# A change to a kernel

A Trainium2 kernel in raw Bass. Each change is traced through the code before it is run; then its result is given, and at the end why.

## The inputs

From the reference program:

~~~python
kernel_name = 'mk_gnn_preln_d2_gnn_r32_1e99b1'
~~~

The reference program's inputs, by name, type and shape:

~~~text
x: float32 [50000, 128]
src: int32 [25000]
dst: int32 [25000]
L0_gnn_W0: float32 [128, 128]
L0_gnn_b0: float32 [128]
L0_gnn_cw0: float32 [4]
L0_gnn_cb0: float32 [1]
L0_gnn_a0: float32 [1]
L0_gnn_g0: float32 [128]
L0_gnn_be0: float32 [128]
L0_gnn_blank0: float32 [128]
L0_gnn_W1: float32 [128, 128]
L0_gnn_b1: float32 [128]
L0_gnn_cw1: float32 [4]
L0_gnn_cb1: float32 [1]
L0_gnn_a1: float32 [1]
L0_gnn_g1: float32 [128]
L0_gnn_be1: float32 [128]
L0_gnn_blank1: float32 [128]
L1_gnn_W_msg: float32 [128, 128]
L1_gnn_b_msg: float32 [128]
L1_gnn_W_ih: float32 [384, 128]
L1_gnn_W_hh: float32 [384, 128]
L1_gnn_b_ih: float32 [384]
L1_gnn_b_hh: float32 [384]
~~~

## The kernel

This version passes the check below. Parts that the changes do not touch are left out, as marked.

~~~python
from contextlib import ExitStack
import concourse.bass as bass
from concourse import mybir
F32 = mybir.dt.float32
BF16 = mybir.dt.bfloat16
I32 = mybir.dt.int32
ALU = mybir.AluOpType
ACT = mybir.ActivationFunctionType
AX = mybir.AxisListType
P = 128
N, D, E = 50000, 128, 25000
LO, HI = 128, 392
NPAD = LO * HI
EC = 196
EPAD = P * EC
EREM = E - (P - 1) * EC
RT = 8
NCH = NPAD // (P * RT)
LASTP = (N - (NCH - 1) * P * RT) // RT
EQ = EC // NCH
# ... lines 21 to 51 left out
def chunk_loop(eng, body, n=NCH, steps=None, per=0, peel=2):
    for i in range(peel):
        body(i, i % 2, i // 2)
    def both(k):
        body(2 * k + peel, 0, k + peel // 2)
        body(2 * k + peel + 1, 1, k + peel // 2)
    engine_loop(eng, (n - peel) // 2, both, steps, 2 * per)
    if n % 2:
        body(n - 1, 0, n // 2)
def two_halves(eng, first, second, half=EPAD // CW, tail=0):
    for c in range(3):
        first(c, c % 2, c // 2)
    def a(k):
        first(2 * k + 3, 1, k + 1)
        first(2 * k + 4, 0, k + 2)
    engine_loop(eng, half // 2 - 1, a)
    second(half, 1, half // 2)
    def b(k):
        second(2 * k + half + 1, 0, k + (half + 1) // 2)
        second(2 * k + half + 2, 1, k + (half + 1) // 2)
    engine_loop(eng, (half - tail) // 2, b)
    for c in range(2 * half - tail, 2 * half):
        second(c, c % 2, c // 2)
def behind(par, use, lag):
    return (par - lag) % 2, use - (lag + 1 - par) // 2
def need(eng, sem, value):
    if not (isinstance(value, int) and value <= 0):
        eng.wait_ge(sem, value)
def build(nc, x, src, dst, conv, gru, out, upto=99):
    ctx = ExitStack()
    def sb(name, shape, dt=F32, c=ctx):
        return c.enter_context(nc.sbuf_tensor(name, shape, dt))
    def pb(name, shape, dt=F32, c=ctx):
        return c.enter_context(nc.psum_tensor(name, shape, dt))
    def sem(name):
        return ctx.enter_context(nc.semaphore(name))
    def dram(name, shape, dt=F32):
        return nc.dram_tensor(name, shape, dt).ap()
    h_tab = [dram("h0_tab", (NPAD, D)), dram("h1_tab", (NPAD, D))]
    o_tab = [dram("o0_tab", (NPAD, D)), dram("o1_tab", (NPAD, D))]
    x2_tab = dram("x2_tab", (NPAD, IDW))
    ht_tab = dram("ht_tab", (D, NPAD))
    msg_tab = [dram("msg0_tab", (NPAD, D)), dram("msg1_tab", (NPAD, D))]
    node_tab = dram("node_tab", (NPAD, 2), I32)
    sort_tab = dram("sort_tab", (EPAD, 2), I32)
    with ctx:
        ident = sb("ident", [P, P])
        identb = sb("identb", [P, P], BF16)
        ones = sb("ones", [P, P])
        ones_last = sb("ones_last", [P, P])
        later = sb("later", [P, P])
# ... lines 103 to 133 left out
        with c1:
# ... lines 135 to 147 left out
            def _(sp):
                sp.wait_ge(s_ms, 2)
                m = (P - 1) * EC
                for t, s, o in ((edge_src, src, 0), (edge_dst, dst, 1)):
# ... lines 152 to 157 left out
                loads.append(sp.dma_start(edge_dst[1:P, 0:1], dst[0:m].rearrange("(p j) -> p j", j=EC)[:, EC - 1:EC],
                                          allow_slow_non_contiguous=True))
                for i in range(2):
                    W, b, cw, cb, a, g, be, bl = conv[i]
# ... lines 162 to 218 left out
                for i in range(2):
                    st.mark(nc.vector.tensor_tensor(blank_p[i][:], pbl[i][:], bb[i][:], ALU.add))
                st.wait()
                for i in range(2):
                    st.mark(nc.vector.tensor_scalar(blank_o[i][:], blank_p[i][:], cwb[i][:, 0:1], cbb[i][:, 0:1],
                                                    ALU.mult, ALU.add))
                for m in range(1, 4):
                    st.wait()
                    for i in range(2):
                        st.mark(nc.vector.scalar_tensor_tensor(blank_o[i][:], blank_p[i][:], cwb[i][:, m:m + 1],
                                                               blank_o[i][:], ALU.mult, ALU.add))
                st.wait()
                for i in range(2):
                    st.mark(nc.vector.tensor_copy(filled[i][:].rearrange("p (t f) -> p t f", f=D),
                                                  blank_o[i][:].unsqueeze(1).to_broadcast([P, RT, D])))
                st.wait()
            @block.tensor
            def _(pe):
                pe.wait_ge(s_dv, 11)
                for i in range(2):
                    nc.tensor.matmul(pbl[i][:], blw[i][:], wt[i][:], start=True, stop=True).then_inc(s_pe, 1)
        if upto <= 1:
            return
        s_fill = sem("s2_fill")
        s_xin = [sem("s2_x0"), sem("s2_x1")]
        s_xfree = [sem("s2_xf0"), sem("s2_xf1")]
        s_pad = sem("s2_pad")
        s_stat = sem("s2_stat")
        s_root = sem("s2_root")
        s_cols = sem("s2_cols")
        s_rows = sem("s2_rows")
        s_hout = [sem("s2_h0"), sem("s2_h1")]
        s_dv2 = sem("s2_dve")
        s_tick = sem("s2_tick")
        s_all = sem("s2_allsrc")
        s_dig = sem("s2_digits")
        s_stage = sem("s2_stage")
        s_low = sem("s2_low")
        s_hot = sem("s2_hot")
        s_hotT = sem("s2_hotT")
        s_hotc = sem("s2_hotc")
        s_cnt = sem("s2_cnt")
        s_run = sem("s2_run")
        s_look = sem("s2_look")
        s_red = sem("s2_red")
        cnt_lo = sb("cnt_lo", [P, EQ, HI])
        c2 = ExitStack()
        with c2:
# ... lines 267 to 277 left out
            hot_lo = sb("hot_lo", [P, 2, EQ, P], BF16, c2)
            hot_hi = sb("hot_hi", [P, 2, EQ, HI], BF16, c2)
            dig = sb("dig", [P, 2, EQ], F32, c2)
# ... lines 281 to 283 left out
            before = sb("before", [P, EC], F32, c2)
            sums = sb("sums", [P, 2, EQ], F32, c2)
# ... lines 286 to 289 left out
            psL = [pb(f"psL{i}", [P, HI], F32, c2) for i in range(EQ)]
            block = c2.enter_context(nc.Block())
            DV = 2 * RT + 4 + EQ
            @block.sync
            def _(sp):
                sp.wait_ge(s_pad, 1)
                sp.dma_start(allsrc[:, 0:E], src.partition_broadcast(P)).then_inc(s_all, 16)
                xf = x[0:(NCH - 1) * P * RT, :].rearrange("(c p t) f -> c p t f", p=P, t=RT)
# ... lines 298 to 305 left out
                chunk_loop(sp, load, NCH - 1)
                sp.wait_ge(s_xfree[0], NCH // 2 + 1)
                sp.wait_ge(s_pad, 2)
                sp.dma_start(xb[0][0:LASTP], x[(NCH - 1) * P * RT:N, :].rearrange("(p t) f -> p t f", t=RT)
                             ).then_inc(s_xin[0], 16)
                for q in range(2):
                    sp.dma_start(of[q][NCH - 1], filled[q][:]).then_inc(s_fill, 16)
                sp.wait_ge(s_fill, 16 * 2 * NCH)
            @block.gpsimd
            def _(pool):
                nc.gpsimd.memset(allsrc[:, E:EPAD], NPAD).then_inc(s_pad, 1)
                pool.wait_ge(s_dig, 1)
                pool.sem_inc(s_tick, 1)
                def chunk(i, par, use):
                    pool.wait_ge(s_red, EQ * i)
                    pool.sem_inc(s_tick, 1)
                    nc.gpsimd.tensor_copy(dig[:, par, :], hif[:, bass.ds(EQ * i, EQ)]).then_inc(s_stage, 1)
                    pool.wait_ge(s_stage, i + 1)
                    pool.sem_inc(s_tick, 1)
                    for q in range(EQ):
                        nc.gpsimd.tensor_scalar(hot_hi[:, par, q, :], iota_w[:], dig[:, par, q:q + 1], None,
                                                ALU.is_equal).then_inc(s_hot, 1)
                chunk_loop(pool, chunk)
                pool.wait_ge(s_hot, EC)
                pool.wait_ge(s_xfree[0], NCH // 2 + 1)
                nc.gpsimd.memset(xb[0][96:P], 0.0).then_inc(s_pad, 1)
            @block.vector
            def _(dve):
                st = Steps(dve, s_dv2)
                ev = allsrc[:, :].rearrange("p (q j) -> p q j", j=EC)
                st.mark(nc.vector.memset(cnt_lo[:, 0], 0.0))
                st.mark(nc.vector.tensor_copy(srcf[:], edge_src[:, 0:EC]))
                st.mark(nc.vector.tensor_scalar(tmpi[:], edge_src[:, 0:EC], LO - 1, None, ALU.bitwise_and))
                st.wait()
                st.mark(nc.vector.tensor_copy(lof[:], tmpi[:]))
                st.wait()
                st.mark(nc.vector.tensor_scalar(tmpi[:], edge_src[:, 0:EC], 7, None, ALU.logical_shift_right))
                st.wait()
                st.mark(nc.vector.tensor_copy(hif[:], tmpi[:]))
                st.mark(nc.vector.tensor_scalar(earlier[:], iota_w[:, 0:P], iota_p[:, 0:1], None, ALU.is_lt))
                st.wait()
                dve.sem_inc(s_dig, 1)
                dve.sem_inc(s_run, 1)
                dve.sem_inc(s_red, EQ)
                dve.wait_ge(s_all, 16)
                def reduce(i, par):
                    for q in range(EQ):
                        dve.wait_ge(s_look, EQ * i + q + 1)
                        dve.wait_ge(s_red, EQ * i + q + EQ - 1)
                        nc.vector.tensor_tensor_reduce(
                            out=junk2[:, q % 2], in0=psL[q][:], in1=hot_hi[:, par, q, :], scale=1.0, scalar=0.0,
                            op0=ALU.mult, op1=ALU.add, accum_out=sums[:, 0, q:q + 1]).then_inc(s_red, 1)
# ... lines 358 to 365 stand in the diff
                                                ).then_inc(s_low, 1)
                    dve.wait_ge(s_xin[par], 16 * (use + 1))
                    for t in range(RT):
                        st.mark(nc.vector.bn_stats(stats[:, t, :], xb[par][:, t, :]))
                    for q in range(EQ):
                        if q >= 2:
                            dve.wait_ge(s_dv2, st.here() - 1)
                        st.mark(nc.vector.scalar_tensor_tensor(
                            junk[:, q % 2], ev[:, :, bass.ds(EQ * i + q, 1)].rearrange("p q j -> p (q j)"),
                            srcf[:, bass.ds(EQ * i + q, 1)], earlier[:], ALU.is_equal, ALU.mult,
                            accum_out=sums[:, 1, q:q + 1]))
                    dve.wait_ge(s_dv2, st.here() - EQ)
                    dve.sem_inc(s_tick, 1)
                    for t in range(RT):
                        st.mark(nc.vector.bn_aggr(mv[:, par, t, :], stats[:, t, :]))
# ... lines 381 to 386 stand in the diff
                    st.mark(nc.vector.scalar_tensor_tensor(cols[:, par, 1, :], mv[:, par, :, 0], -1.0,
                                                           cols[:, par, 0, :], ALU.mult, ALU.mult))
                    st.wait()
                    dve.sem_inc(s_cols, 1)
                chunk_loop(dve, chunk, NCH, st, DV)
                reduce(NCH - 2, 1)
                st.wait()
                reduce(NCH - 1, 0)
                st.wait()
                st.mark(nc.vector.tensor_tensor(occ[:], within[:], before[:], ALU.add))
                st.wait()
            @block.tensor
            def _(pe):
                def column(j, q, par, start=False):
                    pe.wait_ge(s_low, j + 1)
                    pe.wait_ge(s_hot, j + 1)
                    pe.wait_ge(s_hotc, j)
                    nc.tensor.transpose(psT[:], hot_lo[:, par, q, :], identb[:]).then_inc(s_hotT, 1)
                    pe.wait_ge(s_run, j + 1)
                    nc.tensor.matmul(psC[:], hot_lo[:, par, q, :], hot_hi[:, par, q, :], start=start, stop=True,
                                     skip_group_check=True).then_inc(s_cnt, 1)
                    if not start:
                        look_up(j - 1, (q - 1) % EQ)
# ... lines 410 to 414 left out
                def chunk(i, par, use):
                    for q in range(EQ):
                        column(EQ * i + q, q, par, isinstance(i, int) and i == q == 0)
                chunk_loop(pe, chunk)
                look_up(EC - 1, EQ - 1)
            @block.scalar
            def _(act):
# ... lines 422 to 424 left out
                def column(j, q):
                    act.wait_ge(s_hotT, j + 1)
                    nc.scalar.activation(hotT[:, q % 2, :], psT[:], ACT.Copy).then_inc(s_hotc, 1)
                    act.wait_ge(s_cnt, j + 1)
                    nc.scalar.activation(cnt_lo[:, (q + 1) % EQ, :], psC[:], ACT.Copy).then_inc(s_run, 1)
                def chunk(i, par, use):
                    act.wait_ge(s_stat, i + 1)
                    nc.scalar.activation(root[:, par], mv[:, par, :, 1], ACT.Sqrt, bias=epsc[:, 0:1]
                                         ).then_inc(s_root, 1)
                    if not isinstance(i, int) or i:
                        for q in range(EQ):
                            column(EQ * (i - 1) + q, q)
                    act.wait_ge(s_cols, i + 1)
                    need(act, s_hout[par], 16 * use)
                    for t in range(RT):
                        nc.scalar.activation(hb[par][:, t, :], xb[par][:, t, :], ACT.Relu,
                                             bias=cols[:, par, 1, t:t + 1], scale=cols[:, par, 0, t:t + 1]
                                             ).then_inc(s_rows, 1)
                    act.wait_ge(s_rows, RT * (i + 1))
                    act.sem_inc(s_xfree[par], 1)
                    act.dma_start(hf[bass.ds(i, 1)].rearrange("c p n -> (c p) n"),
                                  hb[par][:].rearrange("p t f -> p (t f)")).then_inc(s_hout[par], 16)
                chunk_loop(act, chunk)
                for q in range(EQ):
                    column(EQ * (NCH - 1) + q, q)
                act.wait_ge(s_hout[0], 16 * (NCH // 2 + 1))
                act.wait_ge(s_hout[1], 16 * (NCH // 2))
        if upto <= 2:
            return
        s_dv3 = sem("s3_dve")
        s_pe3 = sem("s3_pe")
        s_out3 = sem("s3_out")
        node_look = sb("node_look", [P, HI, 2], I32)
        pay0 = sb("pay0", [P, EC, 2], I32)
        c3 = ExitStack()
        with c3:
            has = sb("has", [P, HI], F32, c3)
            ones_w = sb("ones_w", [P, HI], F32, c3)
            upto_hi = sb("upto_hi", [P, 2, HI], F32, c3)
            rank = sb("rank", [P, 2, HI], F32, c3)
            late = sb("late", [P, HI], F32, c3)
            ps = [pb(f"ps3_{i}", [P, HI], F32, c3) for i in range(4)]
            block = c3.enter_context(nc.Block())
            @block.vector
            def _(dve):
                st = Steps(dve, s_dv3)
                st.mark(nc.vector.tensor_scalar(has[:], cnt_lo[:, 0], 0.0, None, ALU.is_gt))
                st.mark(nc.vector.memset(ones_w[:], 1.0))
                st.mark(nc.vector.memset(pay0[:, :, 0], 0))
                st.mark(nc.vector.memset(pay0[:, :, 1], -FAR))
                st.mark(nc.vector.tensor_scalar(late[:], iota_w[:], float(LO), iota_p[:, 0:1], ALU.mult, ALU.add))
# ... lines 476 to 496 left out
                st.wait()
                st.mark(nc.vector.tensor_scalar(rank[:, 1], rank[:, 1], float(EPAD), None, ALU.add))
                st.wait()
                st.mark(nc.vector.tensor_tensor(rank[:, 1], rank[:, 1], late[:], ALU.add))
                st.wait()
                st.mark(nc.vector.tensor_copy(node_look[:, :, 0], rank[:, 0]))
                st.mark(nc.vector.tensor_copy(node_look[:, :, 1], rank[:, 1]))
                st.mark(nc.vector.tensor_copy(node_pos[:], rank[:, 1]))
                st.wait()
            @block.tensor
            def _(pe):
                pe.wait_ge(s_dv3, 1)
                for q, m in enumerate((cnt_lo[:, 0], has[:])):
                    nc.tensor.matmul(ps[2 * q][:], ones[:], m, start=True, stop=True).then_inc(s_pe3, 1)
                    nc.tensor.matmul(ps[2 * q + 1][:], later[:], m, start=True, stop=True).then_inc(s_pe3, 1)
            @block.sync
            def _(sp):
                sp.wait_ge(s_dv3, 5)
                sp.dma_start(sort_tab.rearrange("(p j) w -> p j w", j=EC), pay0[:]).then_inc(s_out3, 16)
                sp.wait_ge(s_dv3, 22)
                sp.dma_start(node_tab.rearrange("(p j) w -> p j w", j=HI), node_look[:]).then_inc(s_out3, 16)
                sp.wait_ge(s_out3, 32)
        if upto <= 3:
            return
        def pool_columns(pool, name, cbuf, table, idx, cols, scatter):
            s_cp = sem(name + "_cp")
            s_dma = [sem(name + "_d0"), sem(name + "_d1")]
            s_tk = sem(name + "_tk")
            ib = sb(name + "_ib", [P, 2, JG], I32, cbuf)
            rb = sb(name + "_rb", [P, 2, JG, 2], I32, cbuf)
            st = Steps(pool, s_cp)
            def group(i, par, use):
                pool.wait_ge(s_dma[par], 16 * JG * use)
                if not scatter:
                    take(i - 2, par)
                st.mark(nc.gpsimd.tensor_copy(ib[:, par], idx[:, bass.ds(JG * i, JG)]))
                if scatter:
                    st.mark(nc.gpsimd.tensor_copy(rb[:, par], cols[:, bass.ds(JG * i, JG), :]))
                st.wait()
                pool.sem_inc(s_tk, 1)
                issue(par)
            def take(i, par):
                st.mark(nc.gpsimd.tensor_copy(cols[:, bass.ds(JG * i, JG), :], rb[:, par]))
                st.wait()
            def issue(par):
                for q in range(JG):
# ... lines 543 to 565 left out
        def convolve(layer):
# ... lines 567 to 579 left out
            with c:
# ... lines 581 to 594 left out
                def _(pool):
# ... lines 596 to 610 left out
                    def scatter(i, par, use):
                        need(pool, s_sc[par], 16 * JG * use)
# ... lines 613 to 621 left out
                    def group(i, par, use):
                        gather(i, par)
                        if not isinstance(i, int) or i:
                            scatter(i - 1, 1 - par, use + par - 1)
                    chunk_loop(pool, group, NG, st, 2)
# ... lines 627 to 630 left out
                def _(act):
                    act.sem_inc(s_halo, 2)
                    bl = blank_p[layer][:].unsqueeze(1)
                    def group(i, par, use):
# ... lines 635 to 641 left out
                        if not isinstance(i, int) or i:
# ... lines 643 to 646 left out
                    chunk_loop(act, group, NG)
                @block.vector
                def _(dve):
# ... lines 650 to 654 left out
                    def group(i, par, use):
# ... lines 656 to 669 left out
                        need(dve, s_sc[par], 16 * JG * use)
# ... lines 671 to 693 left out
                    chunk_loop(dve, group, NG, st, group_marks)
        def statistics(layer, pool_work=None):
# ... lines 696 to 704 left out
            with c:
# ... lines 706 to 717 left out
                def _(sp):
# ... lines 719 to 723 left out
                    chunk_loop(sp, load)
# ... lines 725 to 729 left out
                def _(dve):
                    st = Steps(dve, s_dv)
                    def chunk(i, par, use):
                        dve.wait_ge(s_in[par], 32 * (use + 1))
                        nc.vector.scalar_tensor_tensor(ob[par][:], hb[par][:], ab[layer][:, 0:1], ob[par][:],
                                                       ALU.mult, ALU.add).then_inc(s_u, 1)
                    chunk_loop(dve, chunk)
                    dve.wait_ge(s_pe, NCH)
# ... lines 738 to 759 left out
                def _(act):
                    def chunk(i, par, use):
                        act.wait_ge(s_u, i + 1)
                        act.wait_ge(s_fr[par], use + 1)
                        nc.scalar.activation(sq[par][:], ob[par][:], ACT.Square).then_inc(s_q, 1)
                    chunk_loop(act, chunk)
# ... lines 766 to 768 left out
                def _(pe):
                    for par in range(2):
                        pe.sem_inc(s_fr[par], 1)
                    def chunk(i, par, use):
                        first, last = (isinstance(i, int) and i == v for v in (0, NCH - 1))
                        w = ones_last if last else ones
                        for t, s, ps in ((ob, s_u, psU), (sq, s_q, psQ)):
                            pe.wait_ge(s, i + 1)
                            for q in range(2):
                                ins = nc.tensor.matmul(ps[:], w[:], t[par][:, 512 * q:512 * (q + 1)],
                                                       start=first and q == 0, stop=last and q == 1,
                                                       skip_group_check=True)
                        ins.then_inc(s_pe, 1)
                        pe.wait_ge(s_pe, i + 1)
                        pe.sem_inc(s_fr[par], 1)
                    chunk_loop(pe, chunk)
        bn_s = [sb(f"bn_s{i}", [P, D]) for i in range(2)]
        bn_t = [sb(f"bn_t{i}", [P, D]) for i in range(2)]
        def apply0(pool_work):
# ... lines 788 to 792 left out
            with c:
# ... lines 794 to 798 left out
                def _(sp):
                    def load(i, par, use):
                        need(sp, s_out[par], 16 * use)
# ... lines 802 to 804 left out
                    chunk_loop(sp, load)
# ... lines 806 to 809 left out
                def _(act):
# ... lines 811 to 814 left out
                    chunk_loop(act, store)
                    act.wait_ge(s_out[0], 16 * (NCH // 2 + 1))
                    act.wait_ge(s_out[1], 16 * (NCH // 2))
                @block.vector
                def _(dve):
# ... lines 820 to 822 left out
                    def chunk(i, par, use):
                        dve.wait_ge(s_in[par], 32 * (use + 1))
                        normalise(nc, st, hb[par], ob[par][:], ab[0], sc, sh)
                        st.wait()
                        dve.sem_inc(s_r, 1)
                    chunk_loop(dve, chunk, NCH, st, 4)
        def apply1():
# ... lines 830 to 836 left out
            s_pad = sem("a1_pad")
            c = ExitStack()
            with c:
# ... lines 840 to 847 left out
                m = (NCH - 1) * P * RT
# ... lines 849 to 852 left out
                def _(sp):
                    def load(i, par, use):
                        last = isinstance(i, int) and i == NCH - 1
# ... lines 856 to 859 left out
                        if last:
                            sp.wait_ge(s_pad, 1)
# ... lines 862 to 864 left out
                    chunk_loop(sp, load)
                @block.vector
                def _(dve):
# ... lines 868 to 876 left out
                    def chunk(i, par, use):
                        last = isinstance(i, int) and i == NCH - 1
                        dve.wait_ge(s_in[par], 48 * (use + 1) + (16 if last else 0))
                        normalise(nc, st, hb[par], ob[par][:], ab[1], sc, sh)
                        need(dve, s_out[par], 16 * RT * use)
                        st.mark(nc.vector.tensor_copy(rb[par][:, :, D].bitcast(I32), number[:]))
                        st.wait()
                        st.mark(nc.vector.tensor_scalar(number[:], number[:], float(P * RT), None, ALU.add))
                        st.wait()
                        st.mark(nc.vector.tensor_tensor(rb[par][:, :, 0:D], ob[par][:], xb[par][:], ALU.add))
                        st.wait()
                        dve.sem_inc(s_r, 1)
                        dve.sem_inc(s_free, 1)
                    chunk_loop(dve, chunk, NCH, st, 7)
                @block.gpsimd
                def _(pool):
                    st = Steps(pool, s_cp)
                    def chunk(i, par, use):
                        if isinstance(i, int) and i == NCH - 1:
                            pool.wait_ge(s_free, NCH - 2 + 1)
                            nc.gpsimd.memset(xb[0][:], 0.0).then_inc(s_pad, 1)
                        need(pool, s_out[par], 16 * RT * use)
                        st.mark(nc.gpsimd.tensor_copy(pi[:, par], node_pos[:, bass.ds(RT * i, RT)]))
                        st.wait()
                        pool.wait_ge(s_r, i + 1)
                        pool.sem_inc(s_tk, 1)
                        for t in range(RT):
                            pool.indirect_dma_start(x2_tab, bass.IndirectOffsetOnAxis(ap=pi[:, par, t:t + 1], axis=0),
                                                    rb[par][:, t, :], None).then_inc(s_out[par], 16)
                    chunk_loop(pool, chunk, NCH, st, 1)
                    pool.wait_ge(s_out[0], 16 * RT * (NCH // 2 + 1))
                    pool.wait_ge(s_out[1], 16 * RT * (NCH // 2))
        convolve(0)
        if upto <= 4:
            return
        statistics(0, lambda pool, c: pool_columns(pool, "lks", c, node_tab, src_at, look, False))
        if upto <= 5:
            return
        apply0(lambda pool, c: pool_columns(pool, "lkd", c, node_tab, dst_at, pair, False))
        if upto <= 6:
            return
        s_dv4 = sem("s4_dve")
        c4 = ExitStack()
        with c4:
            pf = sb("pf", [P, EC], F32, c4)
            pi4 = sb("pi4", [P, EC], I32, c4)
            pj4 = sb("pj4", [P, EC], I32, c4)
            pg = sb("pg", [P, EC], F32, c4)
            ph = sb("ph", [P, EC], F32, c4)
            block = c4.enter_context(nc.Block())
            @block.vector
            def _(dve):
                st = Steps(dve, s_dv4)
                def do(ins):
                    st.mark(ins)
                    st.wait()
                do(nc.vector.tensor_copy(pf[:], look[:, :, 0]))
                do(nc.vector.tensor_tensor(pf[:], pf[:], occ[:], ALU.add))
                do(nc.vector.tensor_copy(pi4[:], pf[:]))
                do(nc.vector.tensor_scalar(pj4[:], pi4[:], P - 1, None, ALU.bitwise_and))
                do(nc.vector.tensor_copy(pg[:], pj4[:]))
                do(nc.vector.tensor_scalar(pj4[:], pi4[:], 7, None, ALU.logical_shift_right))
                do(nc.vector.tensor_copy(ph[:], pj4[:]))
                do(nc.vector.scalar_tensor_tensor(pf[:], pg[:], float(EC), ph[:], ALU.mult, ALU.add))
                do(nc.vector.tensor_copy(pg[:], edge_src[:, 0:EC]))
                do(nc.vector.tensor_scalar(pg[:], pg[:], float(NPAD), None, ALU.is_ge))
                do(nc.vector.scalar_tensor_tensor(sort_at[:], pg[:], float(FAR), pf[:], ALU.mult, ALU.add))
                do(nc.vector.tensor_copy(pair[:, :, 0], pair[:, :, 1]))
                do(nc.vector.tensor_copy(pair[:, :, 1], look[:, :, 1]))
        convolve(1)
        statistics(1, lambda pool, c: pool_columns(pool, "srt", c, sort_tab, sort_at, pair, True))
        if upto <= 7:
            return
        apply1()
        if upto <= 8:
            return
        W_msg, b_msg, W_ih, W_hh, b_ih, b_hh = gru
        wih = sb("wih", [P, 3 * D])
        whh = sb("whh", [P, 3 * D])
        wmsg = sb("wmsg", [P, D])
        bmsg = sb("bmsg", [P, D])
        bih = sb("bih", [P, 3])
        bhh = sb("bhh", [P, 3])
        brz = sb("brz", [P, 2])
        agg = sb("agg", [P, EPAD + CW])
        sorted_ = sb("sorted", [P, EC, 2], I32)
        base = sb("base", [1, EC], I32)
        lrank = sb("lrank", [P, EC])
        srow = sb("srow", [P, EC], I32)
        s_hst = [sem("g_hst0"), sem("g_hst1")]
        s_mst = [sem("g_mst0"), sem("g_mst1")]
        NPC = NPAD // CW
        NB = NPC // 2
        FIRST = [NB - NB // 2, NB // 2]
        TPC = CW // P
        x2v = x2_tab.rearrange("(c p t) w -> c p t w", p=P, t=TPC)
        htv = ht_tab.rearrange("f (c n) -> f c n", n=CW)
        msgv = [t.rearrange("(c p t) f -> c p (t f)", p=P, t=TPC) for t in msg_tab]
# ... lines 975 to 989 left out
        with c5:
# ... lines 991 to 1004 left out
            def _(sp):
# ... lines 1006 to 1012 left out
                def chunk(i, par, use):
                    need(sp, s_relu, 2 * TPC * (i - 1))
                    sp.dma_start(xb[par][:], x2v[bass.ds(2 * i, 2)].rearrange("c p t w -> p c t w")
                                 ).then_inc(s_xin[par], 16)
                    if not isinstance(i, int) or i >= 2:
                        store_h(i - 2, par)
                    if not isinstance(i, int) or i >= 3:
                        store_m(i - 3, 1 - par)
# ... lines 1021 to 1027 left out
                chunk_loop(sp, chunk, NB, peel=4)
# ... lines 1029 to 1040 left out
            def _(dve):
# ... lines 1042 to 1054 left out
                def evacuate(i, par, use, h):
                    dve.wait_ge(s_pm, 2 * i + h + 1)
                    need(dve, s_mst[par], 16 * use)
                    nc.vector.tensor_tensor(mb[par][:, h], psM[h][:], bmsg[:].unsqueeze(1).to_broadcast([P, TPC, D]),
                                            ALU.add).then_inc(s_me, 1)
                def chunk(i, par, use):
                    dve.wait_ge(s_xin[par], 16 * (use + 1))
                    for t in range(2 * TPC):
                        st.mark(nc.vector.bn_stats(stats[:, t, :], xb[par][:, t // TPC, t % TPC, 0:D]))
                    st.wait()
                    dve.sem_inc(s_tk, 1)
                    for t in range(2 * TPC):
                        st.mark(nc.vector.bn_aggr(mv[:, par, t, :], stats[:, t, :]))
                    st.wait()
                    dve.sem_inc(s_stat, 1)
                    dve.wait_ge(s_root, i + 1)
                    st.mark(nc.vector.reciprocal(cols[:, par, 0, :], root[:, par, :]))
                    st.wait()
                    st.mark(nc.vector.scalar_tensor_tensor(cols[:, par, 1, :], mv[:, par, :, 0], -1.0,
                                                           cols[:, par, 0, :], ALU.mult, ALU.mult))
                    st.wait()
                    dve.sem_inc(s_cols, 1)
                    if not isinstance(i, int) or i >= 2:
                        for h in range(2):
                            evacuate(i - 2, *behind(par, use, 2), h)
                chunk_loop(dve, chunk, NB, st, 4 * TPC + 2)
# ... lines 1081 to 1084 left out
            def _(act):
                def copy_state(i, par, use, h):
                    act.wait_ge(s_tr, TPC * (2 * i + h + 1))
                    need(act, s_hst[par], 16 * use)
                    need(act, s_pm, 2 * i + h - 3)
                    nc.scalar.activation(hT[par][:, h].rearrange("f (p t) -> f t p", t=TPC), psT[h][:], ACT.Copy
                                         ).then_inc(s_hT, 1)
                def chunk(i, par, use):
                    act.wait_ge(s_stat, i + 1)
                    nc.scalar.activation(root[:, par], mv[:, par, :, 1], ACT.Sqrt, bias=epsc[:, 0:1]
                                         ).then_inc(s_root, 1)
                    if not isinstance(i, int) or i >= 1:
                        for h in range(2):
                            copy_state(i - 1, *behind(par, use, 1), h)
                    act.wait_ge(s_cols, i + 1)
                    need(act, s_tr, 2 * TPC * (i - 1))
                    for t in range(2 * TPC):
                        nc.scalar.activation(rb[par][:, t // TPC, t % TPC, :], xb[par][:, t // TPC, t % TPC, 0:D],
                                             ACT.Relu, bias=cols[:, par, 1, t:t + 1], scale=cols[:, par, 0, t:t + 1]
                                             ).then_inc(s_relu, 1)
                chunk_loop(act, chunk, NB, peel=4)
# ... lines 1106 to 1108 left out
            def _(pe):
                pe.wait_ge(s_srt, 1)
                nc.tensor.matmul(psR[:], row0[:], rankf[:], start=True, stop=True).then_inc(s_srt, 1)
                pe.wait_ge(s_w, 16 * 7)
                def messages(i, par, h):
                    pe.wait_ge(s_hT, 2 * i + h + 1)
                    need(pe, s_me, 2 * i + h - 1)
                    for t in range(TPC):
                        ins = nc.tensor.matmul(psM[h][:, t, :], hT[par][:, h, t:CW:TPC], wmsg[:], start=True, stop=True)
                    ins.then_inc(s_pm, 1)
                def chunk(i, par, use):
                    for h in range(2):
                        pe.wait_ge(s_relu, TPC * (2 * i + h + 1))
                        need(pe, s_hT, 2 * i + h - 1)
                        for t in range(TPC):
                            nc.tensor.transpose(psT[h][:, t, :], rb[par][:, h, t, :], ident[:]).then_inc(s_tr, 1)
                    if not isinstance(i, int) or i >= 1:
                        for h in range(2):
                            messages(i - 1, 1 - par, h)
                chunk_loop(pe, chunk, NB)
                for h in range(2):
                    messages(NB - 1, 0, h)
        if upto <= 9:
            return
        HALF = NPC // 2
        TQ = EC // HALF
        s_hin = [sem("r_hin0"), sem("r_hin1")]
        s_g = [sem("r_g0"), sem("r_g1")]
        s_ib = sem("r_ib")
        s_clr = sem("r_clear")
        s_hn, s_pr, s_pz, s_pi = sem("r_hn"), sem("r_pr"), sem("r_pz"), sem("r_pi")
        s_r, s_z, s_n = sem("r_r"), sem("r_z"), sem("r_n")
        s_t1, s_t2 = sem("r_t1"), sem("r_t2")
        s_d1, s_d2, s_h = sem("r_d1"), sem("r_d2"), sem("r_h")
        s_di = sem("r_dist")
        s_sb, s_sel, s_ev = sem("r_sb"), sem("r_sel"), sem("r_ev")
        s_pm, s_me = sem("r_pm"), sem("r_me")
        s_x2 = [sem("r_x0"), sem("r_x1")]
        s_fin = [sem("r_fin0"), sem("r_fin1")]
        s_tk = sem("r_tick")
        c6 = ExitStack()
        with c6:
            hin = [sb(f"r_hin{i}", [P, CW], F32, c6) for i in range(2)]
            hnew = [sb(f"r_hnew{i}", [P, CW], F32, c6) for i in range(2)]
            rs = [sb(f"r_r{i}", [P, CW], F32, c6) for i in range(2)]
            zs = [sb(f"r_z{i}", [P, CW], F32, c6) for i in range(2)]
# ... lines 1155 to 1178 left out
            def _(sp):
                def step(s, src_m, dst_m, last):
# ... lines 1181 to 1188 left out
                    def load_x2(c, par, use):
                        need(sp, s_fin[par], 16 * TPC * use)
                        sp.dma_start(x2b[par][:], x2v[bass.ds(c, 1)].rearrange("c p t w -> (c p) t w")
                                     ).then_inc(s_x2[par], 16)
                    def chunk(c, par, use):
                        sp.wait_ge(s_d1, done + c + 1)
                        sp.sem_inc(s_tk, 1)
                        if not isinstance(c, int) or c < NPC - 2:
                            load(c + 2, par)
                        if not last:
                            sp.wait_ge(s_h, done + c + 3)
                            sp.dma_start(htv[:, bass.ds(c, 1), :].rearrange("f c n -> f (c n)"), hnew[par][:]
                                         ).then_inc(s_hst[par], 16)
                        if not isinstance(c, int) or c >= 1:
                            if not last:
                                store_m(c - 1, 1 - par)
                            elif not isinstance(c, int) or c < NPC - 1:
                                load_x2(c + 1, *behind(par, use, -1))
# ... lines 1207 to 1211 left out
                    two_halves(sp, chunk, chunk, tail=2)
# ... lines 1213 to 1219 left out
            def _(pool):
# ... lines 1221 to 1223 left out
                def step(s, src_m, dst_m, last):
# ... lines 1225 to 1247 left out
                    def first(c, par, use):
                        gather(c, par)
                        if last and not (isinstance(c, int) and c < 2):
# ... lines 1251 to 1264 left out
            def _(pe):
                def step(s, src_m, dst_m, last):
# ... lines 1267 to 1301 left out
                    def first(c, par, use):
                        gates(c, par, use, False)
                        if not (isinstance(c, int) and c == 0):
                            finish(c - 1, 1 - par)
                        tiles(c, par, use)
                    def second(c, par, use):
                        if isinstance(c, int) and c == HALF:
# ... lines 1309 to 1315 left out
            def _(act):
                act.sem_inc(s_r, 1)
                act.sem_inc(s_z, 1)
                def step(s, src_m, dst_m, last):
# ... lines 1320 to 1328 left out
                    def chunk(c, par, edges):
                        if not edges:
                            select(c)
                        act.wait_ge(s_pr, done + c + 1)
                        nc.scalar.activation(rs[par][:], psR[:], ACT.Sigmoid, bias=brz[:, 0:1]).then_inc(s_r, 1)
                        act.wait_ge(s_pz, done + c + 1)
                        act.wait_ge(s_d2, done + c)
                        nc.scalar.activation(zs[par][:], psZ[:], ACT.Sigmoid, bias=brz[:, 1:2]).then_inc(s_z, 1)
                        act.wait_ge(s_h, done + c + 1)
                        if edges:
                            act.wait_ge(s_t2, HALF * s + c - HALF + 2)
                        else:
                            act.wait_ge(s_t1, done + c + 3)
                        nc.scalar.activation(ns[par][:], ts[par][:], ACT.Tanh, bias=bih[:, 2:3]).then_inc(s_n, 1)
                    two_halves(act, lambda c, par, use: chunk(c, par, False), lambda c, par, use: chunk(c, par, True))
                steps(act, step)
            @block.vector
            def _(dve):
# ... lines 1347 to 1354 left out
                def step(s, src_m, dst_m, last):
# ... lines 1356 to 1368 left out
                    def evacuate(c, par, use):
                        dve.wait_ge(s_pm, done + c + 1)
                        if last:
                            dve.wait_ge(s_x2[par], 16 * (use + 1))
                            need(dve, s_fin[par], 16 * TPC * use)
# ... lines 1374 to 1403 left out
                    def first(c, par, use):
                        if isinstance(c, int) and c == 0:
# ... lines 1406 to 1408 left out
                        if isinstance(c, int) and c == 1:
                            dve.wait_ge(s_clr, chunks + 1)
                        update(c - 1, *behind(par, use, 1), (lambda: add(c - 1, 0, at), lambda: add(c - 1, 1, at)))
                        if not isinstance(c, int) or c >= 2:
# ... lines 1413 to 1416 left out
                    def second(c, par, use):
                        if isinstance(c, int) and c == HALF:
# ... lines 1419 to 1440 left out
_CONV = ["W", "b", "cw", "cb", "a", "g", "be", "blank"]
_GRU = ["W_msg", "b_msg", "W_ih", "W_hh", "b_ih", "b_hh"]
def kernel(**inputs):
# ... lines 1444 to 1454 left out
    x, src, dst = given("x"), given("src"), given("dst")
    conv = [[given(f"L0_gnn_{p}{i}", p == "W") for p in _CONV] for i in range(2)]
    gru = [given(f"L1_gnn_{p}", p.startswith("W_")) for p in _GRU]
    out = nc.dram_tensor("out_0_dram", (N, D), F32, kind="ExternalOutput").ap()
    build(nc, x, src, dst, conv, gru, out)
    r = _run(nc, [arrays], core_ids=[0])
    return r.results[0]["out_0_dram"]
~~~

## The check

Each version is built for the chip and then run in the instruction-level simulator with its race detector on. The run must end, and the outputs must be finite and agree with the reference within bounds. A version can fail by a data race, a semaphore race, a deadlock, NaN or inf, wrong values, a read of memory that it has not written, or a refusal by the build. The simulator fills memory that was never written with NaN and refuses most reads of bytes that still belong to an earlier tile.

## Change 1, to the kernel above

~~~diff
--- before.py
+++ after.py
@@ -358,8 +358,7 @@
                     dve.wait_ge(s_red, EQ * i + 2 * EQ)
                     st.mark(nc.vector.tensor_copy(before[:, bass.ds(EQ * i, EQ)], sums[:, 0, :]))
                 def chunk(i, par, use):
-                    if not isinstance(i, int) or i >= 2:
-                        reduce(i - 2, par)
+                    need(dve, s_cnt, EQ * (i - 1))
                     for q in range(EQ):
                         nc.vector.tensor_scalar(hot_lo[:, par, q, :], iota_w[:, 0:P],
                                                 lof[:, bass.ds(EQ * i + q, 1)], None, ALU.is_equal
@@ -381,6 +380,8 @@
                     st.wait()
                     dve.sem_inc(s_stat, 1)
                     st.mark(nc.vector.tensor_copy(within[:, bass.ds(EQ * i, EQ)], sums[:, 1, :]))
+                    if not isinstance(i, int) or i >= 2:
+                        reduce(i - 2, par)
                     dve.wait_ge(s_root, i + 1)
                     st.mark(nc.vector.reciprocal(cols[:, par, 0, :], root[:, par, :]))
                     st.wait()
~~~

### Trace

1. The hunks.
 - Hunk 1: the head of the vector engine's `chunk` loses `reduce(i - 2, par)` and gains `need(dve, s_cnt, EQ * (i - 1))`. It touches `hot_lo`, `s_cnt` and `s_low`.
 - Hunk 2: `reduce(i - 2, par)` now follows the `within` copy and precedes `dve.wait_ge(s_root, i + 1)`. It touches `psL`, `hot_hi`, `junk2`, `sums[:, 0]`, `before`, `s_look`, `s_red` and the mark order on `s_dv2`.

2. Constants: NPAD = 50176, NCH = 49, EC = 196, EQ = 4, RT = 8. `chunk_loop` peels i = 0 and 1, loops 23 times over pairs 2..47, and ends with body(48, 0, 24).

3. Does the new wait protect `hot_lo[:, par]`? Its readers are `transpose(psT[:], hot_lo[:, par, q, :], ...)` and the count matmul with `.then_inc(s_cnt, 1)`.
 - i = 0 gives -4 and i = 1 gives 0; both are skipped, as first uses of the two halves.
 - i = 2 waits for 4, columns 0..3 (chunk 0). i = 20 waits for 76, through column 75, the last of chunk 18. i = 48 waits for 188, the end of chunk 46.
 - Each column's transpose precedes its matmul, and the Trainium skill (TensorE) states that matmuls complete in program order, a transpose being a matmul in transpose mode. `look_up(j - 1, (q - 1) % EQ)` is given no parity, so its call selects no `hot_lo` half; its body is left out. Only the matmul is shown raising `s_cnt`. The reuse is ordered.

4. Can the new wait stall forever? At i it needs column 4(i-1)-1.
 - That matmul waits `s_run` 4(i-1): one initial count plus scalar columns through 4(i-1)-2. Those run in scalar chunk i-1, after `s_stat` i and before its wait on `s_cols`. Vector chunk i-1 has already raised `s_stat`.
 - Its `hot_hi` needs pool chunk i-2, which waits `s_red` 4(i-2). With the initial 4, that is reduces through chunk i-4, done in vector chunk i-2.
 - The tensor queue also passes look_ups of chunk i-2. If lines 410 to 414 hold back reuse of `psL[q]`, the count needed is the reduce of chunk i-3, which vector chunk i-1 performed. No cycle appears.

5. Can the delayed `reduce(i - 2)` block itself? Take i = 2: q = 3 waits `s_look` 4, look_up(3), issued after column 4.
 - Column 4 needs `s_low` 5 and `s_hot` 5. Vector chunk 1 supplied the first; pool chunk 1 waits `s_red` 4, met initially.
 - Its transpose needs `s_hotc` 4 and its matmul `s_run` 5: scalar columns 0..3, in scalar chunk 1, gated by `s_stat` 2, already given.
 - At i = 20, column 76 needs pool chunk 19, hence `s_red` 76: reduces through chunk 17, run in vector chunk 19. The chain closes there too.

6. Does scalar chunk i wait on the reduce while the vector engine waits on the scalar engine? Scalar chunk i issues Sqrt, raising `s_root`, before columns of chunk i-1. Those may need `reduce(i - 2)`. The vector engine raises `s_stat` before that reduce, and the reduce needs only scalar columns of chunk i-2. The later `s_root` wait is met by the early Sqrt. No loop.

7. Is `hot_hi[:, par]` overwritten before the reduce reads it? Pool chunk i waits `s_red` 4i, met only after all four reduces of chunk i-2. The late reduce therefore delays the pool but keeps the order. Reads of `hot_hi` and `psL` remain behind `s_look`.

8. `sums` and `before`: `within` reads `sums[:, 1, :]`, while the following reduce writes `sums[:, 0, q:q + 1]`, disjoint bytes. `dve.wait_ge(s_red, EQ * i + 2 * EQ)` precedes the `before` copy. The `st.wait()` after `reciprocal` comes after that copy's mark, so the next reduce may overwrite `sums[:, 0]`. `junk2` alternates behind `s_red` as before.

9. Mark counts: 8 bn_stats + 4 comparisons + 8 bn_aggr + `within` + `before` + `reciprocal` + `cols` = 24 = DV, so a loop pair still totals 48. The `here() - 1` and `here() - EQ` waits count back over marks whose local order is unchanged.

10. Other shared buffers: `mv[:, par]` and `cols[:, par]` reuse follow earlier `s_root` waits, independent of the reduce. The tail `reduce(NCH - 2, 1)` handles chunk 47 and the next handles 48; body 48 handled 46. Every chunk is reduced once with its own parity.

11. The riskiest new access is rewriting `hot_lo` before the reduce; `need(dve, s_cnt, EQ * (i - 1))` closes it. The moved reduce keeps its producers ahead of it. The forecast is a pass, with the hidden body of `look_up` as the remaining uncertainty.

Verdict before the run: it passes the check (chance of passing: 88 in 100).

### Result

The version deadlocked.

~~~text
DeadlockException: Deadlock detected!
simulate(): machine quiescent with 30 timeline(s) still parked — deadlock:
  core 0 I-1138: parked on SemWait { wait: SyncWait { sync_type: semaphore, id: 111, ant_name: Some("s2_stat"), wait_mode: sem_ge_imm, wait_value: Some(49), wait_reg: None }, receive_overhead_ns: 8 }
  core 0 I-220: parked on SemWait { wait: SyncWait { sync_type: semaphore, id: 110, ant_name: Some("s2_pad"), wait_mode: sem_ge_imm, wait_value: Some(2), wait_reg: None }, receive_overhead_ns: 0 }
  core 0 I-293: parked on SemWait { wait: SyncWait { sync_type: semaphore, id: 129, ant_name: Some("s2_red"), wait_mode: sem_ge_imm, wait_value: Some(192), wait_reg: None }, receive_overhead_ns: 8 }
  core 0 I-680: parked on SemWait { wait: SyncWait { sync_type: semaphore, id: 106, ant_name: Some("s2_x0"), wait_mode: sem_ge_imm, wait_value: Some(400), wait_reg: None }, receive_overhead_ns: 7 }
[cut]
~~~

## Trying a fix

The message, which is cut, shows a ring at i = 48. The vector engine waits for `s2_x0` 400 = 16 * 25. The sync engine's last load, which raises it, waits for `s2_pad` 2. The pool raises that only in the memset after its `chunk_loop`, but pool chunk 48 waits for `s2_red` 192 = 4 + 4 * 47, so for `reduce(46)`. The moved `reduce(i - 2, par)` puts that behind `dve.wait_ge(s_xin[par], 16 * (use + 1))`. The scalar wait for `s2_stat` 49 only follows. The repair tried here is to release the padding without `reduce(46)`. Issuing the memset at the head of pool chunk 48, behind `s_xfree[0]`, does so and keeps every reduce where the change put it; `apply1` already pads inside its last chunk.

~~~diff
--- before.py
+++ after.py
@@ -318,4 +318,7 @@
                 pool.sem_inc(s_tick, 1)
                 def chunk(i, par, use):
+                    if isinstance(i, int) and i == NCH - 1:
+                        pool.wait_ge(s_xfree[0], NCH // 2 + 1)
+                        nc.gpsimd.memset(xb[0][96:P], 0.0).then_inc(s_pad, 1)
                     pool.wait_ge(s_red, EQ * i)
                     pool.sem_inc(s_tick, 1)
@@ -328,6 +331,4 @@
                 chunk_loop(pool, chunk)
                 pool.wait_ge(s_hot, EC)
-                pool.wait_ge(s_xfree[0], NCH // 2 + 1)
-                nc.gpsimd.memset(xb[0][96:P], 0.0).then_inc(s_pad, 1)
             @block.vector
             def _(dve):
~~~

The sync engine waits for `s_xfree[0]` 25 just before `s_pad` 2, so that count was already reached in the deadlock and the earlier memset can run. The load, the statistics, `reduce(46)` and pool chunk 48 then follow. The early wait needs scalar chunk 46, which uses only pool columns already issued. The memset still follows the last readers of `xb[0]` and precedes the load. A remaining risk is a race that the deadlock hid, most likely at `hot_lo` behind `s_cnt`. Chance of passing: 88 in 100.

The patched version failed with a data race.

~~~text
RaceCondition: Serialization hazard (Pool instruction with Q7 core 6 writing SBUF partitions 96-111 then Pool instruction with Q7 core 0 writing SBUF partitions 96-111): the earlier instruction is Pool instruction #251 and engine Pool is only synchronized with Pool instructions through #247 when the current instruction issues; two Q7 cores both reading, or both writing, the same 16 SBUF partitions at the same time can corrupt data and hang the Pool engine (seen on trn2 hardware). Make the Pool engine wait for the earlier instruction's completion before it issues the current one.
Earlier instruction:
[cut]
~~~

### A second try, on top of the first

The deadlock no longer shows, but the first patch fell short. It moved the memset of `xb[0][96:P]` and left behind `pool.wait_ge(s_hot, EC)`, which had stood ahead of it. The Q7 cores are counted from the operand's start partition, so core 0 of this memset writes partitions 96-111, which core 6 writes in a `tensor_scalar` starting at partition 0. Pool instruction #251, likely the last `hot_hi` write of chunk 47, is not waited for; the knowledge stops at #247, likely the copy behind `s_stage`. The rest of the message is cut. All 4 * 48 = 192 `hot_hi` writes must finish before the memset, so the wait is for `s_hot` `EQ * i`. The same slip follows it: the `dig` copy starts at partition 0, so it must wait for the memset, `s_pad` 2.

~~~diff
--- before.py
+++ after.py
@@ -319,6 +319,8 @@
                 def chunk(i, par, use):
                     if isinstance(i, int) and i == NCH - 1:
+                        pool.wait_ge(s_hot, EQ * i)
                         pool.wait_ge(s_xfree[0], NCH // 2 + 1)
                         nc.gpsimd.memset(xb[0][96:P], 0.0).then_inc(s_pad, 1)
+                        pool.wait_ge(s_pad, 2)
                     pool.wait_ge(s_red, EQ * i)
                     pool.sem_inc(s_tick, 1)
~~~

At the head of pool chunk 48 the pool has issued 4 * 48 = 192 comparisons, so `s_hot` reaches 192 without any other engine's help. `s_pad` reaches 2 by the memset itself, after the early memset of `allsrc`. Both waits therefore end, and they separate the differently mapped Q7 cores on either side. The scheme that broke the deadlock is unchanged. What remains is a later race in the last chunk or its tail that neither run has shown. Chance of passing: 90 in 100.

The patched version passed the check.

The pass confirms the whole patch: no deadlock, no core race. It cures the fault and keeps the moved reduce and the `s_cnt` wait; it was not run on a chip. No run tested `pool.wait_ge(s_pad, 2)` alone, and the second try was wrong that the `dig` copy must have it. That copy stands behind `s_red` 192, which needs `reduce(46)`; the vector engine issues that only after `s_x0` 400, and the load that raises it waits for `s_pad` 2. The copy was therefore already ordered after the memset, and the added wait only states this directly. `pool.wait_ge(s_hot, EC)` no longer guards a memset.

## Why change 1 failed

Work moved down past a wait must not be needed by whatever satisfies that wait. In the first kernel `reduce(i - 2, par)` stood ahead of `dve.wait_ge(s_xin[par], 16 * (use + 1))`, so Pool could finish its last chunk and pad without the last load.

By the code, the increments stand behind one another in program order, so a chip would hang too; the Trainium skill on debugging hangs lists unsatisfiable semaphore waits as a cause.

The second fault came with the first patch. Queue order alone does not keep two Q7 cores off the same 16 partitions, so when two Pool instructions with different start partitions have different cores both reading, or both writing, the same 16 partitions, the later one must be ordered after the earlier one's completion, by a direct wait, through a chain of waits or by an explicit drain. The wait for `s_hot` had supplied it ahead of the memset, and nothing in that block followed the memset.

The trace in hindsight. Steps 5 to 7 missed the cycle. Step 5 tried i = 2 and i = 20 and then declared the chain closed, without the last trip i = 48, the only one whose load stands behind Pool's second `s_pad` increment. The chain it followed, the waits inside `reduce`, closes at i = 48 as well; what it left out is the wait that now stands ahead of the reduce. Step 6 tested the moved reduce only against the scalar engine.

Step 7 came closest, but concluded that the late reduce "delays the pool but keeps the order". It assumed that delaying Pool holds up nothing the vector engine needs first.

All of the lines that lead round the cycle were printed. Step 11 therefore closed the wrong risk. The counts in steps 4, 5, 7 and 9 hold on recount. The core race was not in the change under trace; it arose when the first patch moved the memset, and the patched version orders it on both sides.

To carry over. When a call that raises a semaphore is moved down past a wait, follow that wait to its producer on every engine, and do so on the peeled last trip, where padding or tail code can make the producer wait for the moved call. When a Pool instruction is moved to mend it, check that its completion waits still order it, and compare the partitions and start partitions of its new neighbours.
